# A change to a kernel

A Trainium2 kernel in raw Bass. Each change is traced through the code before it is run; then its result is given, and at the end why.

## The inputs

From the reference program:

~~~python
kernel_name = 'mk_flamingo_gated_d2_seqx_r8_927d6c'
~~~

The reference program's inputs, by name, type and shape:

~~~text
x: float32 [2, 512, 128]
ctx_1024: float32 [2, 154, 128]
g_xattn: float32 [2]
g_ffn: float32 [2]
L0_xattn_Wq: float32 [128, 1024]
L0_xattn_Wk: float32 [128, 1024]
L0_xattn_Wv: float32 [128, 1024]
L0_xattn_Wo: float32 [1024, 128]
L0_xattn_bo: float32 [128]
L0_xattn_q_gamma: float32 [64]
L0_xattn_q_beta: float32 [64]
L0_xattn_k_gamma: float32 [64]
L0_xattn_k_beta: float32 [64]
L0_ffn_w_router: float32 [8, 128]
L0_ffn_w_gate: float32 [256, 128]
L0_ffn_w_down: float32 [8, 128, 256]
L1_xattn_fm_w: float32 [8, 8]
L1_xattn_fm_b: float32 [8]
L1_xattn_fc_w: float32 [128, 256]
L1_xattn_fc_b: float32 [128]
L1_ffn_Wr: float32 [128, 8]
L1_ffn_br: float32 [8]
L1_ffn_W1: float32 [8, 128, 512]
L1_ffn_b1: float32 [8, 512]
L1_ffn_W2: float32 [8, 512, 128]
L1_ffn_b2: float32 [8, 128]
~~~

## The kernel

This version passes the check below. Parts that the changes do not touch are left out, as marked.

~~~python
from contextlib import ExitStack
import numpy as np
import concourse.bass as bass
from concourse import mybir
ALU = mybir.AluOpType
ACT = mybir.ActivationFunctionType
AX = mybir.AxisListType
F32 = mybir.dt.float32
F16 = mybir.dt.float16
BF16 = mybir.dt.bfloat16
U32 = mybir.dt.uint32
P = 128
B, N, D = 2, 512, 128
M = 154
KA, KC, KCP = 128, 26, 32
KW = KA + KCP
TB = N // P
T = B * TB
NH, HD = 16, 64
G = 4
NG = NH // G
GT = B * NG
EPS = 1e-5
E0, F0, CAP = 8, 256, 160
E1, F1 = 8, 512
HC1 = F1 // P
FD = 16
R1 = 32
NB = (N * B + E1 * (P - 1)) // P
WS = 64.0
ROWW = 2 * D + 1
ROW = {}
# ... lines 33 to 37 left out
ROWS = _at
def build(nc, x_d, out_d, rows_d, ident_d, tri_d, ctx_d, wq_d, wk_d, wv_d, wo_d, cols_d, fmq_d, unused_d,
          wgate_d, wdown_d, wrouter_d, fcw_d, wr_d, w1_d, b1_d, w2_d, b2_d):
    with ExitStack() as ctx:
        def sb(name, shape, dt=F32):
            return ctx.enter_context(nc.sbuf_tensor(name, shape, dt))
        def sem(name):
            return ctx.enter_context(nc.semaphore(name))
# ... lines 46 to 50 left out
        eh = sb("eh", [P, 2, G + 1, N], F16)
        el = sb("el", [P, 2, G + 1, N], F16)
        e_flat = e32[:].rearrange("p a b -> p (a b)")
        eh_flat = eh[:].rearrange("p z a b -> p (z a b)").bitcast(F32)
# ... lines 55 to 61 left out
        wkm = stage[:, 4096:5120]
        cols = sb("cols", [P, 6 + T])
        fbias = sb("fbias", [P, 2])
        def row(name):
            a, b = ROW[name]
            return rows[:, a:b]
        ident16 = sb("ident16", [P, P], F16)
        identb = sb("identb", [P, P], BF16)
        big = sb("big", [P, 4 * 2048 + T * NH * P], F16)
        ctxT = sb("ctxT", [P, 2 * B, P])
        th = sb("th", [P, 4])
# ... lines 73 to 82 left out
        km = work[:, 0:4096].rearrange("p (c h a d) -> p c h a d", c=2, h=NH, a=2)
        kT = sb("kT", [P, 2, B, NH, KW], F16)
        qn = work[:, 6144:8192].rearrange("p (z h d) -> p z h d", z=2, h=NH)
        qs = big[:, 4 * 2048:].rearrange("p (t h a d) -> p t h a d", t=T, h=NH, a=2)
        qT = sb("qT", [P, 3, G, N], F16)
        va_flat, vc_flat = (sb(n, [P, 2 * B * NH * HD], F16) for n in ("va", "vc"))
        va = va_flat[:].rearrange("p (v b h d) -> p v b h d", v=2, b=B, h=NH)
        mx0 = sb("mx0", [P, 2, TB, R1], F16)
        mx0T = sb("mx0T", [P, 2, N // G], F16)
        ones16 = sb("ones16", [P, R1], F16)
        onesblk = sb("onesblk", [P, P], F16)
        kf = e_flat[:, 0:2 * G * KW].rearrange("p (z h k) -> p z h k", z=2, h=G)
        vcb0 = vc_flat[:, 0:2 * GT * 2 * P].rearrange("p (v i a n) -> p v i a n", v=2, i=GT, a=2)
        o0 = work[:, 0:GT * 2 * N].rearrange("p (i a n) -> p i a n", i=GT, a=2)
        norm = big[:, 0:2048].bitcast(F32)
        s0T, s0R = norm[:, 0:N].rearrange("p (i r) -> p i r", r=R1), norm[:, N:2 * N]
        rs0 = sb("rs0", [P, N // R1])
        obo = sb("obo", [P, 2, D])
        wrt = sb("wrt", [P, 2, 8])
        b1c = sb("b1c", [P, E1, HC1])
        b2s = sb("b2s", [E1, D])
        trib = sb("trib", [P, P], BF16)
        onesb = sb("onesb", [P, P], BF16)
        wgs = sb("wgs", [P, 2, F0], F16)
        gt = sb("gt", [P, 8, T, 8])
        g1 = sb("g1", [P, 4, T])
        g8 = sb("g8", [P, 2, T, 8])
        gi = sb("gi", [P, T, 8], U32)
        maskb = sb("maskb", [P, T, 8], BF16)
        qs_flat = big[:, 4 * 2048:]
        wdf, wgf = stage[:, 0:2048], stage[:, 2048:2304]
        fmq = stage[:, 2560:3072].rearrange("p (g j r) -> p g j r", g=NG, j=G)
        fcw = stage[:, 4096:4608].rearrange("p (g n) -> p g n", g=NG)
        wds = qs_flat[:, 4096:8192].rearrange("p (v c n) -> p v c n", v=2, c=2)
        hs = work[:, 0:2048].rearrange("p (c n) -> p c n", c=2)
        hh0 = work[:, 2048:4096].bitcast(F16).rearrange("p (c v n) -> p c v n", c=2, v=2)
        part = work[:, 4096:4096 + 2 * D].rearrange("p (z d) -> p z d", z=2)
        ctx2 = ctxT[:].rearrange("p c k -> p (c k)")
        zv = work[:, 7168:7680].rearrange("p (b c h d) -> p b c h d", b=B, c=2, h=NH)
# ... lines 122 to 129 left out
              el[:].rearrange("p z a b -> p (z a b)").bitcast(F32).rearrange("p (j n) -> p j n", j=G + 1))
        o1 = work[:, 0:GT * N].rearrange("p (i n) -> p i n", i=GT)
        spare = qT[:].rearrange("p z j n -> p (z j n)").bitcast(F32)
        mx1 = spare[:, 0:256].rearrange("p (z t r) -> p z t r", z=2, t=TB)
        mxT = spare[:, 256:512].rearrange("p (z n) -> p z n", z=2)
        u1 = spare[:, 512:1024].rearrange("p (i r) -> p i r", r=R1)
        u2 = spare[:, 1024:1536].rearrange("p (i r) -> p i r", r=R1)
        kc = spare[:, 1536:2560].rearrange("p (i n) -> p i n", i=GT)
        rs1 = sb("rs1", [P, N // R1])
        w1f = stage[:, 0:2048].rearrange("p (z v n) -> p z v n", z=2, v=2)
        w1s = big[:, 0:E1 * 2048].rearrange("p (e v n) -> p e v n", e=E1, v=2)
        kT_flat = kT[:].rearrange("p w b h k -> p (w b h k)")
        xs_rows = work[:, 0:NB * ROWW].rearrange("p (b d) -> p b d", b=NB)
        ys_rows = work[:, NB * ROWW:NB * (ROWW + D)].rearrange("p (b d) -> p b d", b=NB)
        xsT = kT_flat[:, 0:2 * NB * P].rearrange("p (v n) -> p v n", v=2)
        hT = kT_flat[:, 2 * NB * P:2 * NB * P + 4 * 2 * F1].rearrange("p (z v n) -> p z v n", z=4, v=2)
        h32 = stage[:, 1024:3072].rearrange("p (z n) -> p z n", z=4)
        ids_i = sb("ids_i", [P, NB], U32)
        oh8 = sb("oh8", [E1, NB], F16)
        b2hl = sb("b2hl", [E1, 2, D], F16)
        e8 = sb("e8", [P, 6, 8])
        e88 = sb("e88", [P, 8, 8])
        slots = sb("slots", [P, T])
        slots_i = sb("slots_i", [P, T], U32)
        bexp = sb("bexp", [P, 2, NB])
        bexp_i = sb("bexp_i", [1, NB], U32)
        boh = sb("boh", [P, NB, E1])
        b1w = e_flat[:, 2 * T * D:2 * T * D + NB * HC1 * E1].rearrange("p (b c e) -> p b c e", b=NB, c=HC1)
        b1s = sb("b1s", [P, NB, HC1])
        slot16 = sb("slot16", [P, 2 * 512], F16)
        xt = eh_flat[:, 0:T * D].bitcast(F16).rearrange("p (v t d) -> p v t d", v=2, t=T)
        picks = tuple(f.bitcast(F16).rearrange("p (t n) -> p t n", t=T)
                      for f in (el[:].rearrange("p z a b -> p (z a b)").bitcast(F32)[:, 0:T * 256], work[:, 6144:8192]))
        xs_d = nc.dram_tensor("sorted_tokens", (NB * P, ROWW), F32, kind="Internal").ap()
        ps = ctx.enter_context(nc.psum_tensor("ps", [P, 8, 512], F32))
        dma = {n: sem("ld_" + n) for n in ("x", "rows", "ident", "tri", "ctx", "wq", "wk", "wv",
                                           "wo", "small", "wdown", "wgate", "fcw", "fmq")}
        dma_e = [sem(f"ld_expert{r}") for r in range(2)]
# ... lines 168 to 204 left out
        s_oh = sem("block_expert_rows")
        s_b2 = sem("b2_split")
# ... lines 207 to 264 left out
        s_mz = sem("maxima_table_zeroed")
# ... lines 266 to 284 left out
        def hi_by_dve(b):
            return b % 3 == 2
        def hi_done(b):
            return sum(hi_by_dve(i) == hi_by_dve(b) for i in range(b + 1))
        JOBS = (("kv", 0), ("kv", 1), ("q", 0), ("q", 1), ("q", 2), ("q", 3), ("kv", 2), ("kv", 3),
                ("q", 4), ("q", 5), ("q", 6), ("q", 7))
        NJ = len(JOBS)
        KTJOB = (3, 4, 5, 6, 9, 10, 11, 12)
        PROJ = []
# ... lines 294 to 300 left out
        def tail_values(part, b, j):
            lo = R1 * j
            return vcb0[lo:lo + KC, part, NG * b:NG * b + NG, :, lo:lo + R1]
        def tail_of(pv, j):
            return pv.rearrange("p (g j) (a d) -> p g j a d", j=G, a=2)[R1 * j:R1 * j + KC, :, j]
        def job_of(what, i):
            return JOBS.index(("q" if what == "q" else "kv", i))
        def pair(n):
            b = 2 * (n % 3)
            return ps[:, b:b + 2, :]
        def pair_of(what, i):
            return pair(PROJ.index((what, i)))
        q_stack = qs.rearrange("p t h a d -> p t h (a d)")
        def busy(pe, bank, n):
            for _ in range(n):
                pe.matmul(ps[:, bank, :], ident16[:], ident16[:].unsqueeze(1).to_broadcast([P, N // P, P]), start=True, stop=True)
        def groups():
            return range(-2, GT + 1)
        def where(g, j):
            return G * g + j, g // NG, G * (g % NG) + j
        def q_bank(g, half):
            return 4 if g == 0 and half else 5
        SLOTS = (0, 1, 2, G, 3)
        SL = len(SLOTS)
        def s_bank(n):
            return 2 + n % 2
# ... lines 327 to 375 left out
            def summed(g):
                pe.wait_ge(s_el, SL * (g + 1))
                if g:
                    pe.wait_ge(s_st, g)
                for part, e in enumerate((eh, el)):
                    for j in range(G):
                        pe.matmul(ps[R1 * j:R1 * j + R1, 4, :], ones16[:], e[:, g % 2, j, :], start=(part == 0), stop=False,
                                  tile_position=(0, R1 * j))
                for part, e in enumerate((eh, el)):
                    last = pe.matmul(ps[:, 4, :], onesblk[:], e[:, g % 2, G, :], start=False, stop=(part == 1))
                last.then_inc(s_pv, 1)
# ... lines 387 to 401 left out
            def projected(t, out, groups):
                for g in groups:
                    for half in range(2):
                        last = pe.matmul(out, o0[:, g, half, (t % TB) * P:(t % TB + 1) * P],
                                         wo[:, (2 * (g % NG) + half) * P:(2 * (g % NG) + half + 1) * P],
                                         start=(g % NG == 0 and half == 0), stop=(g % NG == NG - 1 and half == 1))
                return last
# ... lines 409 to 461 left out
        def queries_out(eng, g, half):
            o = ps[:, q_bank(g, half), :].bitcast(F16).rearrange("p (u n) -> p u n", u=2)
            dst = qT[:, g % 3, 2 * half:2 * half + 2, :]
            eng.wait_ge(s_qt, 2 * g + half + 1)
            if half == 1:
                eng.activation(dst, o, ACT.Copy).then_inc(s_qea, 1)
            else:
                eng.tensor_copy(dst, o).then_inc(s_qed, 1)
        def maxima_to_stacks(sp, g):
            sp.wait_ge(s_mt, g + 1)
            for q in range(P // R1):
                sp.dma_start(qT[P - 1:P, g % 3, :, :].rearrange("p j (t q n) -> p (j t) q n", t=TB, q=P // R1)[:, :, q, :],
                             mx0T[R1 * q:R1 * q + G, g % 2, :].rearrange("p (t n) -> p t n", n=R1)).then_inc(s_md[g % 2], 16)
# ... lines 475 to 491 left out
        def attention_pool(pool, beside):
            for g in range(GT):
                for n, slot in enumerate(SLOTS):
                    pool.wait_ge(s_eh, SL * g + n + 1)
                    if g >= 2:
                        pool.wait_ge(s_pv, 3 * (g - 1))
                    pool.tensor_tensor(el[:, g % 2, slot, :], e32[:, slot, :], eh[:, g % 2, slot, :],
                                       ALU.subtract).then_inc(s_el, 1)
                beside(g)
        def attention_dve(dve, link, midway):
            def maxima(g, heads):
                for j in heads:
                    i = G * g + j
                    if j == 0 and g >= 2:
                        dve.wait_ge(s_mt, g - 1)
                    for half in range(2):
                        dve.wait_ge(s_s1, 2 * i + half + 1)
                        dve.tensor_reduce(mx0[:, g % 2, 2 * half:2 * half + 2, j],
                                          ps[:, half, 0:2 * M].rearrange("p (u m) -> p u m", u=2),
                                          AX.X, ALU.max).then_inc(s_mx, 1)
            def maxima_transposed(g):
                dve.wait_ge(s_mx, 2 * G * (g + 1))
                if g >= 2:
                    dve.wait_ge(s_md[g % 2], 64 * (g // 2))
                dve.transpose(mx0T[:, g % 2, :], mx0[:, g % 2].rearrange("p t r -> p (t r)")).then_inc(s_mt, 1)
# ... lines 517 to 542 left out
        def z_bank(g):
            return 5 if g == 1 else 4
        def max_bank(n, u):
            return u if n in (0, 2, 4, 6) else 6 + u
        def max_bank_read(n, u):
            return 2 * (n - (2 if n < 2 * TB else 1)) + u + 1
        def query_features(pe, g):
            if g == 0:
                pe.wait_ge(s_xf, 5)
                pe.wait_ge(dma["fcw"], 16)
            if g == NG:
                pe.wait_ge(s_xf, 6)
            if g == 2:
                pe.wait_ge(s_fq, 1)
            if g >= 3:
                pe.wait_ge(s_ebc, g - 2)
            pe.matmul(ps[:, z_bank(g), :], fmq[:, g % NG].rearrange("p j r -> p (j r)"),
                      xnT[:, N * (g // NG):N * (g // NG) + N], start=True, stop=True).then_inc(s_zq, 1)
        def features_pe(pe):
            def scores_for_max(g, t):
                if t == 0:
                    pe.wait_ge(s_fq, g + 1)
                    if g == 0:
                        pe.wait_ge(s_yw, 2 * T - 2)
                for u in range(2):
                    if g or t >= 2:
                        pe.wait_ge(s_mxb, max_bank_read(TB * g + t, u))
                    lo, hi = 2 * R1 * u, 2 * R1 * u + 2 * R1
                    pe.matmul(ps[:, max_bank(TB * g + t, u), 0:2 * M], qT1[lo:hi, g, t * P:t * P + P], kb[lo:hi, g, 2 * u:2 * u + 2, 0:M],
                              start=True, stop=True, tile_position=(lo, 0)).then_inc(s_s1b, 1)
            def scores(g):
                pe.wait_ge(s_mdb[g % 2], 64 * (g // 2 + 1))
                if g == 0:
                    pe.wait_ge(s_mxb, 2 * 6 + 2)
                    pe.wait_ge(s_yw, 2 * T)
                for j in range(G):
                    if g:
                        pe.wait_ge(s_eb, G * (g - 1) + j + 1)
                    lo, hi = R1 * j, R1 * j + R1
                    pe.matmul(ps[:, j, :], kb[lo:hi, g, j, 0:KA], qT1[lo:hi, g, :], start=True, stop=True,
                              tile_position=(lo, 0)).then_inc(s_sb, 1)
            def scores_c(g):
                pe.wait_ge(s_kc, 1)
                if g:
                    pe.wait_ge(s_ebc, g)
                if g == GT - 2:
                    pe.wait_ge(s_x, 3)
                pe.matmul(ps[:, 4, :], kc[:, g, :], qT1[:, g, :], start=True, stop=True).then_inc(s_sbc, 1)
            def times_values(g):
                b, h = g // NG, G * (g % NG)
                if g == 0:
                    pe.wait_ge(s_fv, 10)
                    pe.wait_ge(s_vz, 5)
                    pe.wait_ge(s_xf, 6)
                else:
                    pe.wait_ge(s_ut, g)
                for j in range(G):
                    pe.wait_ge(s_eb, G * g + j + 1)
                    pe.matmul(ps[R1 * j:R1 * j + R1, 5, :], va1[:, b, h + j, :], e1[g % 2][:, j, :], start=True, stop=False,
                              tile_position=(0, R1 * j))
            def times_tail_values(g):
                pe.wait_ge(s_ebc, g + 1)
                pe.matmul(ps[:, 5, :], vcb[:, g // NG, g % NG, :], e1[g % 2][:, G, :], start=False, stop=True)\
                    .then_inc(s_u1, 1)
            def projected(t, out, groups):
                for g in groups:
                    last = pe.matmul(out, o1[:, g, (t % TB) * P:(t % TB + 1) * P], fcw[:, g % NG],
                                     start=(g % NG == 0), stop=(g % NG == NG - 1))
                return last
# ... lines 612 to 652 left out
        def maxima_to_rows(sp, g):
            sp.wait_ge(s_mtb, g + 1)
            for q in range(P // R1):
                sp.dma_start(qT1[0:P:R1, g, :].rearrange("p (t q n) -> p t q n", t=TB, q=P // R1)[:, :, q, :],
                             mxT[R1 * q:R1 * q + G, g % 2, :].rearrange("p (t n) -> p t n", t=TB)).then_inc(s_mdb[g % 2], 16)
        def features_act(act, beside, first, late):
            def query_features(g):
                act.wait_ge(s_zq, g + 1)
                act.activation(qT1[:, g, :], ps[:, z_bank(g), :], ACT.Exp, bias=fbias[:, 0:1],
                               scale=cols[:, 0:1]).then_inc(s_fq, 1)
            for g in range(3):
                query_features(g)
# ... lines 665 to 680 left out
        def features_max(dve, g):
# ... lines 682 to 685 left out
            for t in range(TB):
                for u in range(2):
                    dve.wait_ge(s_s1b, 2 * (TB * g + t) + u + 1)
                    dve.tensor_reduce(mx1[:, g % 2, t, 2 * u:2 * u + 2],
                                      ps[:, max_bank(TB * g + t, u), 0:2 * M].rearrange("p (j m) -> p j m", j=2),
                                      AX.X, ALU.max, negate=True).then_inc(s_mxb, 1)
            dve.wait_ge(s_mxb, 2 * TB * (g + 1))
            if g >= 2:
# ... lines 694 to 696 left out
            def weighted(g):
                dve.wait_ge(s_u1, g + 1)
                dve.transpose(u1.rearrange("p i r -> p (i r)"), ps[:, 5, :]).then_inc(s_ut, 1)
                dve.wait_ge(s_ut, g + 1)
                link(dve.reciprocal(rs1[:], u1[:, :, FD]))
                link(dve.tensor_tensor(u2[:, :, 0:FD], u1[:, :, 0:FD], rs1[:].unsqueeze(2).to_broadcast([P, N // R1, FD]),
                                       ALU.mult))
                dve.transpose(o1[:, g, :], u2.rearrange("p i r -> p (i r)")).then_inc(s_o1, 1)
# ... lines 705 to 712 left out
        def ln_count(k, u):
            return 2 * k + u if k else 1
        def ln_tiles(k, u):
            return range(TB * u, TB * u + TB) if k else range(T)
        def ln_bank(k, u):
            return 5 if (k, u) == (2, 1) else 6 + u
        def ln_pe(pe, k, u):
            for t in ln_tiles(k, u):
                pe.wait_ge(s_xn, T * k + t + 1)
                pe.transpose(ps[:, ln_bank(k, t // TB), (t % 4) * P:(t % 4 + 1) * P], pay[:, t, 0:D] if k == 3 else xn[:, t, :],
                             ident[:]).then_inc(s_xt, 1)
        def halves(ap):
            return (ap[:, 0:N], ap[:, N:2 * N])
        def ln_act(act, k, u):
            act.wait_ge(s_xt, T * k + TB * (u + 1))
            act.activation(halves(xnT if k else xnT0)[u], ps[:, ln_bank(k, u), :], ACT.Copy).then_inc(s_xf, 1)
            if k == 1:
                act.activation(halves(xh[:, 0, :])[u], ps[:, 6 + u, :], ACT.Copy).then_inc(s_xhi, 1)
        def ln_dve(dve, u):
            dve.wait_ge(s_xhi, u + 1)
            dve.tensor_tensor(halves(xh[:, 1, :])[u], ps[:, 6 + u, :], halves(xh[:, 0, :])[u],
                              ALU.subtract).then_inc(s_xlo, 1)
        def router_pe(pe, k, u):
            pe.wait_ge(dma["small"], 5 * 16)
            pe.wait_ge(s_xf, 4 * k + 2 + u + 1)
            for t in ln_tiles(1, u):
                last = pe.matmul(ps[:, 5, t * 8:t * 8 + 8], xnT[:, t * P:t * P + P], wrt[:, k, :], start=True, stop=True)
            if u:
                last.then_inc(s_rt, 1)
        LG, EX, GA, MA, MB, KM, CO, TM = range(8)
        def wide(ap):
            return ap.unsqueeze(2).to_broadcast([P, T, 8])
        def iota():
            return rows[:, ROW["iota"][0]:ROW["iota"][1]].unsqueeze(1).to_broadcast([P, T, 8])
        def gates_dve(dve, k, link, beside_max=None, beside_index=None):
            dve.wait_ge(s_rt, k + 1)
            lp = ps[:, 5, 0:T * 8].rearrange("p (t e) -> p t e", t=T)
# ... lines 750 to 753 left out
            link(dve.tensor_reduce(g1[:, 0, :], lp, AX.X, ALU.max))
            dve.tensor_tensor(gt[:, LG], lp, wide(g1[:, 0, :]), ALU.subtract).then_inc(s_gm, 1)
            dve.wait_ge(s_ge, k + 1)
            link(dve.tensor_reduce(g1[:, 1, :], gt[:, EX], AX.X, ALU.add))
# ... lines 758 to 764 left out
                def chosen(out):
                    return dve.scalar_tensor_tensor(out=out, in0=iota(), scalar=-8.0, in1=wide(g1[:, 3, :]), op0=ALU.add,
                                                    op1=ALU.is_equal)
# ... lines 768 to 786 left out
        def gates_act(act, k):
            act.wait_ge(s_gm, k + 1)
            act.activation(gt[:, EX], gt[:, LG], ACT.Exp).then_inc(s_ge, 1)
        block = ctx.enter_context(nc.Block())
        @block.sync
        def _(sp):
# ... lines 793 to 811 left out
            for e in range(E1):
# ... lines 813 to 816 left out
                sp.dma_start(w1f[:, e % 2, 0, :], w1_d[e]).then_inc(dma_e[e % 2], 16)
                sp.dma_start(w1f[:, e % 2, 1, :].rearrange("p (c d) -> p c d", c=HC1), w2_d[e]).then_inc(dma_e[e % 2], 16)
            sp.wait_ge(s_sc[0], 16 * TB)
            sp.wait_ge(s_sc[1], 16 * TB)
            def load(q, lo, hi, landed):
                b0, b1 = 4 * q, min(4 * q + 4, NB)
                sp.dma_start(xs_rows[:, b0:b1, lo:hi], xs_d[b0 * P:b1 * P, lo:hi].rearrange("(b p) d -> p b d", p=P))\
                  .then_inc(landed[q], 16)
# ... lines 825 to 831 left out
        def heads(ap):
            return ap.rearrange("p (h d) -> p h d", d=HD)
        def bc(ap, shape, axis):
            return ap.unsqueeze(axis).to_broadcast(shape)
        @block.vector
        def _(dve):
            links = [0]
            reciprocals = [0]
            def link(ins, to=None):
                if to is not None:
                    reciprocals[0] += 1
                    ins.then_inc(to, 1)
                    dve.wait_ge(to, reciprocals[0])
                    return
                links[0] += 1
                ins.then_inc(s_dve, 1)
                dve.wait_ge(s_dve, links[0])
            def rsqrt_newton(y, v, t):
                link(dve.tensor_tensor(t, y, y, ALU.mult))
                link(dve.scalar_tensor_tensor(out=t, in0=t, scalar=-0.5, in1=v, op0=ALU.mult, op1=ALU.mult))
                return dve.scalar_tensor_tensor(out=y, in0=t, scalar=1.5, in1=y, op0=ALU.add, op1=ALU.mult)
            def residual(k, u):
                dve.wait_ge(s_wo, T * k + TB * (u + 1))
                dve.wait_ge(s_bo, 2 * k + 2)
                xs = x[:, TB * u:TB * u + TB, :]
                added = ps[:, 0:TB, 0:D] if u else ps[:, 5 - k, :].rearrange("p (t d) -> p t d", t=TB)
                dve.scalar_tensor_tensor(out=xs, in0=added,
                                         scalar=th[:, k:k + 1], in1=xs, op0=ALU.mult, op1=ALU.add).then_inc(s_x, 1)
                dve.wait_ge(s_x, 2 * k + u + 1)
                statistics_of(range(TB * u, TB * u + TB))
            def statistics_of(tiles):
                for t in tiles:
                    i = dve.bn_stats(st[:, t, :], x[:, t, :])
                link(i)
                for t in tiles:
                    i = dve.bn_aggr(mv[:, t, :], st[:, t, :])
                i.then_inc(s_mv, 1)
            def ln_variance(k, u):
                a, c = ln_tiles(k, u)[0], ln_tiles(k, u)[-1] + 1
                dve.wait_ge(s_mv, ln_count(k, u))
                dve.tensor_scalar(lnv[:, 0, a:c], mv[:, a:c, 1], 1.0, EPS, ALU.mult, ALU.add).then_inc(s_lv, 1)
            def ln_scale(k, u):
                a, c = ln_tiles(k, u)[0], ln_tiles(k, u)[-1] + 1
                dve.wait_ge(s_ly, ln_count(k, u))
                link(rsqrt_newton(lnv[:, 1, a:c], lnv[:, 0, a:c], lnv[:, 2, a:c]))
                for t in ln_tiles(k, u):
                    dve.tensor_scalar(pay[:, t, 0:D] if k == 3 else xn[:, t, :], x[:, t, :], mv[:, t, 0:1], lnv[:, 1, t:t + 1],
                                      ALU.subtract, ALU.mult).then_inc(s_xn, 1)
            def minus_means(w, i):
                link(dve.tensor_reduce(hmean[:, i, :], heads(w), AX.X, ALU.add, negate=True))
                return dve.tensor_scalar(hmean[:, i, :], hmean[:, i, :], 1.0 / HD, None, ALU.mult)
# ... lines 883 to 888 left out
            L = HD - 1
# ... lines 890 to 907 left out
            def counted(ins):
                links[0] += 1
                ins.then_inc(s_dve, 1)
                return links[0]
# ... lines 912 to 919 left out
                def summed(half):
                    dve.wait_ge(s_sqr, 2 * n + half + 1)
                    hs = slice(half * NH // 2, (half + 1) * NH // 2)
                    return dve.tensor_reduce(dst[:, hs], heads(sq[:, n % 2, :])[:, hs, :], AX.X, ALU.add)
# ... lines 924 to 998 left out
            def hidden_lo(u):
                for c in range(2):
                    dve.wait_ge(s_h0, 2 * u + c + 1)
                    dve.tensor_tensor(hh0[:, c, 1, u * N:u * N + N], hs[:, c, u * N:u * N + N],
                                      hh0[:, c, 0, u * N:u * N + N], ALU.subtract).then_inc(s_l0, 1)
            gates_dve(dve, 0, link, None, lambda: hidden_lo(0))
            hidden_lo(1)
# ... lines 1006 to 1015 left out
            def after(count):
                dve.wait_ge(s_dve, count)
# ... lines 1018 to 1066 left out
            def midway():
                residual(1, 0)
                ln_variance(3, 0)
                ln_scale(3, 0)
# ... lines 1071 to 1074 left out
            for u in range(2):
                dve.wait_ge(s_th, u + 1)
                tiles = slice(TB * u, TB * u + TB)
                dve.tensor_tensor(xt[:, 1, tiles], pay[:, tiles, 0:D], xt[:, 0, tiles], ALU.subtract).then_inc(s_tl, 1)
            gates_dve(dve, 1, link)
            dve.wait_ge(s_cum, 2)
            cum = ps[:, 4, 0:T * 8].rearrange("p (t e) -> p t e", t=T)
            total = ps[:, 4, T * 8:T * 8 + 8]
            NBL, FIRST, BASE, END = range(4)
            def w8(ap, axis):
                return ap.unsqueeze(axis).to_broadcast([P, 8, 8])
            link(dve.tensor_tensor(e88[:], w8(total, 2), w8(row("k128"), 1), ALU.is_gt))
            link(dve.tensor_reduce(e8[:, NBL], e88[:], AX.X, ALU.add))
            link(dve.tensor_tensor(e88[:], w8(e8[:, NBL], 1), row("before").rearrange("p (a b) -> p a b", a=8), ALU.mult))
            link(dve.tensor_reduce(e8[:, FIRST], e88[:], AX.X, ALU.add))
            dve.tensor_tensor(e8[:, END], e8[:, FIRST], e8[:, NBL], ALU.add)
            link(dve.tensor_scalar(e8[:, BASE], e8[:, FIRST], float(P), -1.0, ALU.mult, ALU.add))
            link(dve.tensor_tensor(gt[:, TM], cum, e8[:, BASE].unsqueeze(1).to_broadcast([P, T, 8]), ALU.add))
            link(dve.tensor_tensor(gt[:, TM], gt[:, TM], gt[:, MA], ALU.mult))
            link(dve.tensor_reduce(slots[:], gt[:, TM], AX.X, ALU.add))
            dve.tensor_copy(slots_i[:], slots[:]).then_inc(s_sl, 1)
            def picks_of(q):
                for t in range(T):
                    dve.tensor_scalar(picks[q][:, t, :], slot16[:, 512 * q:512 * q + 512], slots[:, t:t + 1], None,
                                      ALU.is_equal).then_inc(s_pk, 1)
            dve.wait_ge(s_si, 1)
            picks_of(0)
            link(dve.tensor_tensor(boh[:], row("block").unsqueeze(2).to_broadcast([P, NB, E1]),
                                   e8[:, END].unsqueeze(1).to_broadcast([P, NB, E1]), ALU.is_ge))
            link(dve.tensor_reduce(bexp[:, 0], boh[:], AX.X, ALU.add))
            link(dve.tensor_scalar(bexp[:, 1], bexp[:, 0], float(E1 - 1), None, ALU.min))
            dve.tensor_copy(bexp_i[:], bexp[0:1, 1]).then_inc(s_be, 1)
            dve.tensor_scalar(oh8[:], bexp[0:E1, 1], cols[0:E1, 4:5], None, ALU.is_equal).then_inc(s_oh, 1)
            picks_of(1)
            link(dve.tensor_tensor(boh[:], row("iota").unsqueeze(1).to_broadcast([P, NB, E1]),
                                   bexp[:, 1].unsqueeze(2).to_broadcast([P, NB, E1]), ALU.is_equal))
            dve.wait_ge(dma["small"], 5 * 16)
            for c in range(HC1):
                last = dve.tensor_tensor(b1w[:, :, c, :], boh[:], b1c[:, :, c].unsqueeze(1).to_broadcast([P, NB, E1]), ALU.mult)
            link(last)
            dve.tensor_reduce(b1s[:].rearrange("p b c -> p (b c)"), b1w.rearrange("p b c e -> p (b c) e"),
                              AX.X, ALU.add).then_inc(s_b1, 1)
            def tokens_lo(q):
                b0, b1 = 4 * q, min(4 * q + 4, NB)
                dve.wait_ge(s_bh, q + 1)
                dve.tensor_tensor(xsT[:, 1, b0 * P:b1 * P], ps[:, 6 + q % 2, 0:(b1 - b0) * P], xsT[:, 0, b0 * P:b1 * P],
                                  ALU.subtract).then_inc(s_bl, 1)
            tokens_lo(0)
            tokens_lo(1)
            for b in range(NB + 2):
                if b in (6, 7):
                    tokens_lo(b - 4)
                if b < NB:
                    if b >= 4:
                        dve.wait_ge(s_y1, b - 3)
                    if hi_by_dve(b):
                        dve.wait_ge(s_h1, HC1 * (b + 1))
                        dve.tensor_copy(hT[:, b % 4, 0, :], h32[:, b % 4, :]).then_inc(s_h1d, 1)
                        dve.wait_ge(s_h1d, hi_done(b))
                    else:
                        dve.wait_ge(s_h1h, hi_done(b))
                    dve.tensor_tensor(hT[:, b % 4, 1, :], h32[:, b % 4, :], hT[:, b % 4, 0, :], ALU.subtract)\
                       .then_inc(s_h1l, 1)
                if b >= 2:
# ... lines 1139 to 1149 left out
        def _(pool):
            pool.memset(qs[:, :, :, 0, HD - 1:HD], 1.0).then_inc(s_ones, 1)
            pool.memset(qs[:, :, :, 1, HD - 1:HD], 0.0).then_inc(s_ones, 1)
            pool.memset(vc_flat[:].bitcast(F32), 0.0).then_inc(s_vz0, 1)
            def cast(dst, src):
                return pool.tensor_scalar(dst, src, 1.0, 0.0, ALU.mult, ALU.add)
            pool.wait_ge(dma["ident"], 16)
            cast(ident16[:], ident[:]).then_inc(s_cst, 1)
            cast(identb[:], ident[:]).then_inc(s_cst, 1)
            pool.wait_ge(s_wc, 1)
            pool.wait_ge(s_beta, 1)
            pool.tensor_tensor(heads(wkm), heads(wk), bc(co[:, 0, :], [P, NH, HD], 1), ALU.mult).then_inc(s_wkm, 1)
            pool.wait_ge(s_wkm, 1)
            pool.tensor_tensor(heads(wkm)[:, :, 0:HD - 1], heads(wkm)[:, :, 0:HD - 1],
                               heads(wkm)[:, :, HD - 1:HD].to_broadcast([P, NH, HD - 1]),
                               ALU.subtract).then_inc(s_wkm, 1)
            pool.wait_ge(dma["tri"], 16)
            cast(trib[:], tri).then_inc(s_cst, 1)
            pool.memset(onesb[:], 1.0).then_inc(s_cst, 1)
            pool.wait_ge(dma["small"], 5 * 16)
            cast(pay[:, :, 2 * D], cols[:, 6:6 + T]).then_inc(s_id, 1)
            cast(b2hl[:, 0, :], b2s[:]).then_inc(s_b2, 1)
            pool.wait_ge(s_b2, 1)
            pool.tensor_tensor(b2hl[:, 1, :], b2s[:], b2hl[:, 0, :], ALU.subtract).then_inc(s_b2, 1)
            pool.memset(mx0[:].rearrange("p z t r -> p (z t r)").bitcast(F32), 0.0).then_inc(s_mz, 1)
            pool.memset(ones16[:], 1.0).then_inc(s_vz0, 1)
            pool.memset(onesblk[:], 0.0).then_inc(s_vz0, 1)
            pool.wait_ge(s_vz0, 3)
            for j in range(G):
                pool.memset(onesblk[R1 * j:R1 * j + KC, R1 * j:R1 * j + R1], 1.0).then_inc(s_vz0, 1)
                pool.wait_ge(s_vz0, 4 + j)
            pool.wait_ge(s_wc, 2)
            pool.tensor_tensor(heads(wq), heads(wq), bc(hmean[:, 1, :], [P, NH, HD], 2), ALU.add).then_inc(s_wc, 1)
            pool.memset(km[:, :, :, 1, HD - 1:HD], 0.0).then_inc(s_ones, 1)
            for n in range(NJ + 2):
                if 0 <= n - 1 < NJ and JOBS[n - 1][0] == "kv":
                    c = JOBS[n - 1][1]
                    pool.wait_ge(s_km, 2 * (c + 1))
                    if c == 2:
                        pool.wait_ge(s_kt, NG)
                    cast(km[:, c % 2, :, 1, 0:HD - 1], km[:, c % 2, :, 0, 0:HD - 1]).then_inc(s_km2, 1)
                if 0 <= n - 2 < NJ and JOBS[n - 2][0] == "q":
                    t = JOBS[n - 2][1]
                    pool.wait_ge(s_qh, t + 1)
                    for h in range(0, NH, G):
                        last = pool.tensor_tensor(qs[:, t, h:h + G, 1, 0:HD - 1], qn[:, t % 2, h:h + G, 0:HD - 1],
                                                  qs[:, t, h:h + G, 0, 0:HD - 1], ALU.subtract)
                    last.then_inc(s_ql, 1)
                if n in KTJOB:
# ... lines 1199 to 1202 left out
                    for j in range(0, G, 2):
                        last = pool.tensor_tensor(kT[:, 1, b, h + j:h + j + 2, :], kf[:, g % 2, j:j + 2, :],
                                                  kT[:, 0, b, h + j:h + j + 2, :], ALU.subtract)
                    last.then_inc(s_kl, 1)
            def beside0(g):
                if g == 3:
# ... lines 1209 to 1211 left out
                    pool.wait_ge(s_bo, 1)
                    pool.tensor_tensor(x[:], x[:], obo[:, 0, :].unsqueeze(1).to_broadcast([P, T, D]),
                                       ALU.add).then_inc(s_bo, 1)
                if g == 0:
                    pool.wait_ge(dma["wgate"], 16)
                    scaled(wgf)
                    link(cast(wgs[:, 0, :], wgf))
                    pool.tensor_tensor(wgs[:, 1, :], wgf, wgs[:, 0, :], ALU.subtract).then_inc(s_wg, 1)
                if g == 1:
                    pool.wait_ge(dma["wdown"], 16)
# ... lines 1222 to 1234 left out
            def link(ins):
                links[0] += 1
                ins.then_inc(s_pool, 1)
                pool.wait_ge(s_pool, links[0])
            wd_hi, wd_lo = (wds[:, w].rearrange("p c n -> p (c n)") for w in range(2))
            def scaled(w):
                link(pool.tensor_scalar(w, w, WS, 0.0, ALU.mult, ALU.add))
            def zeroed(b):
                pool.wait_ge(s_s2, SL * NG * (b + 1))
                pool.wait_ge(s_mx, 2 * G * NG * (b + 1))
                for w in range(2):
                    last = pool.memset(kT[:, w, b].rearrange("p h k -> p (h k)").bitcast(F32), 0.0)
                link(last)
# ... lines 1248 to 1264 left out
            pool.wait_ge(s_bo, 3)
            pool.tensor_tensor(x[:], x[:], obo[:, 1, :].unsqueeze(1).to_broadcast([P, T, D]), ALU.add).then_inc(s_bo, 1)
            def weights_lo(e):
                pool.wait_ge(s_wh, e + 1)
                for v in range(2):
                    pool.tensor_tensor(w1s[:, e, 1, 512 * v:512 * v + 512], w1f[:, e % 2, v, :],
                                       w1s[:, e, 0, 512 * v:512 * v + 512], ALU.subtract).then_inc(s_wl, 1)
            pool.tensor_tensor(slot16[:].rearrange("p (b r) -> p b r", b=8), row("k128").unsqueeze(2).to_broadcast([P, 8, P]),
                               row("place").unsqueeze(1).to_broadcast([P, 8, P]), ALU.add).then_inc(s_si, 1)
            for e in range(E1):
                weights_lo(e)
# ... lines 1276 to 1278 left out
            for t in range(T):
                pool.indirect_dma_start(out=xs_d, out_offset=bass.IndirectOffsetOnAxis(ap=slots_i[:, t:t + 1], axis=0),
                                        in_=pay[:, t, :], in_offset=None).then_inc(s_sc[t // TB], 16)
            def scattered(b):
                pool.wait_ge(s_ye, b + 1)
                if b % 4 == 0:
                    pool.wait_ge(s_ii, b // 4 + 1)
                pool.indirect_dma_start(out=out_d, out_offset=bass.IndirectOffsetOnAxis(
                    ap=ids_i[:, b:b + 1], axis=0), in_=ys_rows[:, b, :], in_offset=None, bounds_check=B * N - 1, oob_is_err=False)\
                    .then_inc(s_fin, 16)
# ... lines 1289 to 1291 left out
        def _(act):
            links = [0]
            def link(ins):
                links[0] += 1
                ins.then_inc(s_act, 1)
                act.wait_ge(s_act, links[0])
            def rsqrt_first(y, v):
                link(act.activation(y, v, ACT.Ln))
                return act.activation(y, y, ACT.Exp, scale=-0.5)
            def inverse(k, u):
                a, c = ln_tiles(k, u)[0], ln_tiles(k, u)[-1] + 1
                act.wait_ge(s_lv, ln_count(k, u))
                rsqrt_first(lnv[:, 1, a:c], lnv[:, 0, a:c]).then_inc(s_ly, 1)
# ... lines 1305 to 1371 left out
            def key_features(r):
                i0, i1 = 3 * r, min(3 * r + 3, GT)
                act.wait_ge(s_zk, r + 1)
                for j in range(G):
                    lo, hi = R1 * j, R1 * j + R1
                    act.activation(kb[lo:hi, i0:i1, j, 0:M],
                                   ps[lo:hi, 6 + r % 2, 0:(i1 - i0) * M].rearrange("p (i m) -> p i m", m=M), ACT.Exp,
                                   bias=fbias[lo:hi, 1:2], scale=cols[lo:hi, 0:1]).then_inc(s_fk, 1)
            key_features(0)
            act.wait_ge(s_zb, 1)
# ... lines 1382 to 1394 left out
            def weights_hi(e):
                act.wait_ge(dma_e[e % 2], 32 * (e // 2 + 1))
                act.activation(w1s[:, e, 0, :], w1f[:, e % 2].rearrange("p v n -> p (v n)"), ACT.Copy).then_inc(s_wh, 1)
            features_act(act, weights_hi, lambda: inverse(2, 1), lambda: inverse(3, 0))
            def tokens_split(u):
                act.wait_ge(s_xn, T * 3 + TB * (u + 1))
                tiles = slice(TB * u, TB * u + TB)
                act.activation(xt[:, 0, tiles], pay[:, tiles, 0:D], ACT.Copy).then_inc(s_th, 1)
# ... lines 1403 to 1410 left out
            def tokens_hi(q):
                b0, b1 = 4 * q, min(4 * q + 4, NB)
                act.wait_ge(s_bt, q + 1)
                act.activation(xsT[:, 0, b0 * P:b1 * P], ps[:, 6 + q % 2, 0:(b1 - b0) * P], ACT.Copy).then_inc(s_bh, 1)
# ... lines 1415 to 1417 left out
            for b in range(NB):
# ... lines 1419 to 1424 left out
                if not hi_by_dve(b):
                    act.wait_ge(s_h1, HC1 * (b + 1))
                    if b >= 4:
                        act.wait_ge(s_y1, b - 3)
# ... lines 1429 to 1432 left out
        def _(pe):
# ... lines 1434 to 1436 left out
            def project(n, x, w):
                for half in range(2):
                    banks_free(n - 3, half)
                    pe.matmul(pair(n)[:, half, :], x, w[:, half * 512:half * 512 + 512], start=True, stop=True)\
                        .then_inc(s_proj, 1)
# ... lines 1442 to 1463 left out
            def banks_free(n, half):
                if n < 0:
                    return
                what, i = PROJ[n]
                if what == "k":
                    pe.wait_ge(s_sqr, 2 * job_of(what, i) + half + 1)
                elif what == "km":
                    pe.wait_ge(s_km, 2 * i + half + 1)
                elif what == "v":
                    pe.wait_ge(s_vl, i + 1)
                else:
                    pe.wait_ge(s_qn, 2 * i + half + 1)
# ... lines 1476 to 1503 left out
            HILO = ((0, 0), (0, 1), (1, 0))
# ... lines 1505 to 1525 left out
            def positions():
                pe.wait_ge(s_mk, 1)
                for t in range(T):
                    for u in range(t + 1):
                        last = pe.matmul(ps[:, 5, t * 8:t * 8 + 8], trib[:] if u == t else onesb[:], maskb[:, u, :],
                                         start=(u == 0), stop=(u == t))
                last.then_inc(s_cum, 1)
            def key_features(r):
                if r == 2:
                    pe.wait_ge(s_fk, G)
                for n, i in enumerate(range(3 * r, min(3 * r + 3, GT))):
                    last = pe.matmul(ps[:, 6 + r % 2, n * M:n * M + M], fmq[:, i % NG].rearrange("p j r -> p (j r)"),
                                     ctx2[:, 2 * P * (i // NG):2 * P * (i // NG) + M], start=True, stop=True)
                last.then_inc(s_zk, 1)
# ... lines 1540 to 1589 left out
            def picked(q):
                for t in range(T):
                    pe.wait_ge(s_pk, T * q + t + 1)
                    for v in range(2):
                        last = pe.matmul(ps[:, 6 + q, :], xt[:, v, t, :], picks[q][:, t, :], start=(t == 0 and v == 0),
                                         stop=(t == T - 1 and v == 1))
                last.then_inc(s_bt, 1)
            pe.wait_ge(s_tl, 2)
            picked(0)
            pe.wait_ge(s_be, 1)
            _, expert = nc.values_load_multi_w_load_instructions(bexp_i[0:1, 0:NB], engines=[pe.engine], min_val=0, max_val=E1 - 1)
            def block_in(q):
                pe.wait_ge(s_xl[q], 16)
                if q >= 2:
                    pe.wait_ge(s_bl, q - 1)
                for b in range(4 * q, min(4 * q + 4, NB)):
                    last = pe.transpose(ps[:, 6 + q % 2, (b % 4) * P:(b % 4 + 1) * P], xs_rows[:, b, 0:D], ident[:])
                last.then_inc(s_bt, 1)
            def block_hidden(b):
                if b >= 2:
                    pe.wait_ge(s_h1, HC1 * (b - 1))
                for c in range(HC1):
                    for i, (v, a) in enumerate(HILO):
                        w = w1s[:, bass.ds(expert[b], 1), v, c * P:(c + 1) * P].rearrange("p a n -> p (a n)")
                        last = pe.matmul(ps[:, b % 2, c * P:(c + 1) * P], w, xsT[:, a, b * P:(b + 1) * P],
                                         start=(i == 0), stop=(i == 2))
                last.then_inc(s_h1p, 1)
            def block_output(b):
                pe.wait_ge(s_h1l, b + 1)
                if b >= 4:
                    pe.wait_ge(s_ye, b - 3)
                y = ps[:, 2 + b % 4, 0:2 * D].rearrange("p (v n) -> p v n", v=2)
                pe.matmul(ps[:, 2 + b % 4, 0:2 * D], oh8[:, b:b + 1].to_broadcast([E1, P]),
                          b2hl[:].rearrange("e v n -> e (v n)"), start=True, stop=False)
                for c in range(HC1):
                    w = w1s[:, bass.ds(expert[b], 1), :, 512 + c * P:512 + (c + 1) * P].rearrange("p a v n -> p (a v) n")
                    for a in ((0, 1) if c == 0 else (1, 0)):
                        last = pe.matmul(y[:, 0:2 - a, :], hT[:, b % 4, a, c * P:(c + 1) * P], w[:, 0:2 - a, :],
                                         start=False, stop=(c == HC1 - 1 and a == 0))
                last.then_inc(s_y1, 1)
            picked(1)
            pe.wait_ge(s_wl, 2 * E1)
            pe.wait_ge(s_oh, 1)
            pe.wait_ge(s_b2, 2)
            for b in range(NB + 2):
                if b < NB:
                    if b % 4 == 0:
                        pe.wait_ge(s_bl, b // 4 + 1)
                    block_hidden(b)
                if b in (4, 5):
                    block_in(b - 2)
                if b >= 2:
                    block_output(b - 2)
NAMES = ("rows", "ident", "tri", "ctx", "wq", "wk", "wv", "wo", "cols", "fmq", "unused", "wgate", "wdown", "wrouter",
         "fcw", "wr", "w1", "b1", "w2", "b2")
def laid_out(i):
    f = {k: np.asarray(v) for k, v in i.items()}
    row = np.zeros((1, ROWS), np.float32)
    for name, v in (("bo", f["L0_xattn_bo"]), ("gq", f["L0_xattn_q_gamma"]), ("bq", f["L0_xattn_q_beta"]),
                    ("gk", f["L0_xattn_k_gamma"]), ("bk", f["L0_xattn_k_beta"]), ("gx", f["g_xattn"]),
                    ("gf", f["g_ffn"]), ("fmb", np.tile(f["L1_xattn_fm_b"], NH)), ("fcb", f["L1_xattn_fc_b"]),
                    ("br", f["L1_ffn_br"]), ("iota", np.arange(8)), ("k128", P * np.arange(8)),
                    ("before", np.tril(np.ones((8, 8)), -1).reshape(-1)), ("block", np.arange(NB)), ("place", np.arange(P))):
        row[0, ROW[name][0]:ROW[name][1]] = v
    c = f["ctx_1024"]
    tiles = []
    for b in range(B):
        tiles.append(c[b, :KA])
        tiles += [np.concatenate([c[b, KA:M], c[b, :KCP - KC]])] * G
    fmq = np.zeros((NH, 8, NG, G, R1), np.float32)
    for h in range(NH):
        for at in (FD, FD + 8):
            fmq[h, :, h // G, h % G, at:at + 8] = f["L1_xattn_fm_w"].T
    fcw = np.zeros((G, R1, NG, D), np.float32)
    fcw[:, 0:FD] = f["L1_xattn_fc_w"].T.reshape(NG, G, FD, D).transpose(1, 2, 0, 3)
    cols = np.zeros((G, R1, 6 + T), np.float32)
    cols[0, 0:E1, 4] = np.arange(E1)
    cols[:, :, 6:] = np.arange(B * N).reshape(T, G, R1).transpose(1, 2, 0)
    unused = np.zeros((P, ROWW), np.float32)
    unused[:, 2 * D] = B * N + np.arange(P)
    cols[:, FD:FD + 8, 0], cols[:, FD + 8:R1, 0] = 1.0, -1.0
    cols[:, FD:R1, 1] = np.tile(f["L1_xattn_fm_b"], 2)
    cols[:, 0:FD, 2] = cols[:, 1:FD, 3] = -200.0
    return {
        "x": f["x"].reshape(B * N, D), "rows": row, "ident": np.eye(P, dtype=np.float32),
        "tri": np.triu(np.ones((P, P), np.float32)),
        "ctx": np.concatenate(tiles).T.reshape(D, 2 * B, P),
        "wq": f["L0_xattn_Wq"], "wk": f["L0_xattn_Wk"], "wv": f["L0_xattn_Wv"], "wo": f["L0_xattn_Wo"].reshape(NG, G, 2, R1, D).transpose(1, 3, 0, 2, 4).reshape(P, NG * 2 * D),
        "cols": cols.reshape(P, 6 + T), "unused": unused, "fmq": fmq.reshape(P, NG, G, R1), "wgate": f["L0_ffn_w_gate"].T,
        "wdown": f["L0_ffn_w_down"].transpose(2, 0, 1).reshape(2, P, E0 * D).transpose(1, 0, 2),
        "wrouter": f["L0_ffn_w_router"].T, "fcw": fcw.reshape(P, NG, D),
        "wr": f["L1_ffn_Wr"], "w1": f["L1_ffn_W1"], "b1": f["L1_ffn_b1"].reshape(E1, HC1, P).transpose(2, 0, 1),
        "w2": f["L1_ffn_W2"].reshape(E1, HC1, P, D).transpose(0, 2, 1, 3), "b2": f["L1_ffn_b2"],
    }
def kernel(**inputs):
    from concourse import bacc
    from concourse.bass_utils import run_bass_kernel_spmd
    nc = bacc.Bacc("TRN2", target_bir_lowering=False, num_devices=1)
    arrays = {k: np.ascontiguousarray(v) for k, v in laid_out(inputs).items()}
    aps = {k: nc.dram_tensor(k + "_in", v.shape, mybir.dt.from_np(v.dtype), kind="ExternalInput").ap()
           for k, v in arrays.items()}
    out = nc.dram_tensor("out", (B * N, D), F32, kind="ExternalOutput").ap()
    build(nc, aps["x"], out, *[aps[k] for k in NAMES])
    r = run_bass_kernel_spmd(nc, [{k + "_in": v for k, v in arrays.items()}], core_ids=[0])
    return r.results[0]["out"].reshape(B, N, D)
~~~

## The check

Each version is built for the chip and then run in the instruction-level simulator with its race detector on. The run must end, and the outputs must be finite and agree with the reference within bounds. A version can fail by a data race, a semaphore race, a deadlock, NaN or inf, wrong values, a read of memory that it has not written, or a refusal by the build. The simulator fills memory that was never written with NaN and refuses most reads of bytes that still belong to an earlier tile.

## Change 1, to the kernel above

~~~diff
--- before.py
+++ after.py
@@ -100,7 +100,7 @@
         obo = sb("obo", [P, 2, D])
         wrt = sb("wrt", [P, 2, 8])
         b1c = sb("b1c", [P, E1, HC1])
-        b2s = sb("b2s", [E1, D])
+        b2s = sb("b2s", [R1 + E1, D])
         trib = sb("trib", [P, P], BF16)
         onesb = sb("onesb", [P, P], BF16)
         wgs = sb("wgs", [P, 2, F0], F16)
@@ -145,8 +145,8 @@
         hT = kT_flat[:, 2 * NB * P:2 * NB * P + 4 * 2 * F1].rearrange("p (z v n) -> p z v n", z=4, v=2)
         h32 = stage[:, 1024:3072].rearrange("p (z n) -> p z n", z=4)
         ids_i = sb("ids_i", [P, NB], U32)
-        oh8 = sb("oh8", [E1, NB], F16)
-        b2hl = sb("b2hl", [E1, 2, D], F16)
+        oh8 = sb("oh8", [R1 + E1, NB], F16)
+        b2hl = sb("b2hl", [R1 + E1, D], F16)
         e8 = sb("e8", [P, 6, 8])
         e88 = sb("e88", [P, 8, 8])
         slots = sb("slots", [P, T])
@@ -1104,7 +1104,7 @@
             link(dve.tensor_reduce(bexp[:, 0], boh[:], AX.X, ALU.add))
             link(dve.tensor_scalar(bexp[:, 1], bexp[:, 0], float(E1 - 1), None, ALU.min))
             dve.tensor_copy(bexp_i[:], bexp[0:1, 1]).then_inc(s_be, 1)
-            dve.tensor_scalar(oh8[:], bexp[0:E1, 1], cols[0:E1, 4:5], None, ALU.is_equal).then_inc(s_oh, 1)
+            dve.tensor_scalar(oh8[:], bexp[0:R1 + E1, 1], cols[0:R1 + E1, 4:5], None, ALU.is_equal).then_inc(s_oh, 1)
             picks_of(1)
             link(dve.tensor_tensor(boh[:], row("iota").unsqueeze(1).to_broadcast([P, NB, E1]),
                                    bexp[:, 1].unsqueeze(2).to_broadcast([P, NB, E1]), ALU.is_equal))
@@ -1168,9 +1168,10 @@
             pool.memset(onesb[:], 1.0).then_inc(s_cst, 1)
             pool.wait_ge(dma["small"], 5 * 16)
             cast(pay[:, :, 2 * D], cols[:, 6:6 + T]).then_inc(s_id, 1)
-            cast(b2hl[:, 0, :], b2s[:]).then_inc(s_b2, 1)
+            cast(b2hl[:], b2s[:]).then_inc(s_b2, 1)
             pool.wait_ge(s_b2, 1)
-            pool.tensor_tensor(b2hl[:, 1, :], b2s[:], b2hl[:, 0, :], ALU.subtract).then_inc(s_b2, 1)
+            pool.tensor_tensor(b2hl[R1:R1 + E1, :], b2s[R1:R1 + E1, :], b2hl[R1:R1 + E1, :], ALU.subtract).then_inc(s_b2, 1)
+            pool.wait_ge(s_b2, 2)
             pool.memset(mx0[:].rearrange("p z t r -> p (z t r)").bitcast(F32), 0.0).then_inc(s_mz, 1)
             pool.memset(ones16[:], 1.0).then_inc(s_vz0, 1)
             pool.memset(onesblk[:], 0.0).then_inc(s_vz0, 1)
@@ -1619,13 +1620,13 @@
                 if b >= 4:
                     pe.wait_ge(s_ye, b - 3)
                 y = ps[:, 2 + b % 4, 0:2 * D].rearrange("p (v n) -> p v n", v=2)
-                pe.matmul(ps[:, 2 + b % 4, 0:2 * D], oh8[:, b:b + 1].to_broadcast([E1, P]),
-                          b2hl[:].rearrange("e v n -> e (v n)"), start=True, stop=False)
                 for c in range(HC1):
                     w = w1s[:, bass.ds(expert[b], 1), :, 512 + c * P:512 + (c + 1) * P].rearrange("p a v n -> p (a v) n")
                     for a in ((0, 1) if c == 0 else (1, 0)):
                         last = pe.matmul(y[:, 0:2 - a, :], hT[:, b % 4, a, c * P:(c + 1) * P], w[:, 0:2 - a, :],
-                                         start=False, stop=(c == HC1 - 1 and a == 0))
+                                         start=(c == 0 and a == 0), stop=(c == HC1 - 1 and a == 0))
+                        if c == 0 and a == 0:
+                            pe.matmul(y[:, 0], oh8[:, b:b + 1].to_broadcast([R1 + E1, P]), b2hl[:], start=False, stop=False)
                 last.then_inc(s_y1, 1)
             picked(1)
             pe.wait_ge(s_wl, 2 * E1)
@@ -1663,7 +1664,10 @@
     fcw = np.zeros((G, R1, NG, D), np.float32)
     fcw[:, 0:FD] = f["L1_xattn_fc_w"].T.reshape(NG, G, FD, D).transpose(1, 2, 0, 3)
     cols = np.zeros((G, R1, 6 + T), np.float32)
-    cols[0, 0:E1, 4] = np.arange(E1)
+    cols[:, :, 4] = -1.0
+    cols[0:2, 0:E1, 4] = np.arange(E1)
+    b2 = np.zeros((R1 + E1, D), np.float32)
+    b2[0:E1] = b2[R1:] = f["L1_ffn_b2"]
     cols[:, :, 6:] = np.arange(B * N).reshape(T, G, R1).transpose(1, 2, 0)
     unused = np.zeros((P, ROWW), np.float32)
     unused[:, 2 * D] = B * N + np.arange(P)
@@ -1679,7 +1683,7 @@
         "wdown": f["L0_ffn_w_down"].transpose(2, 0, 1).reshape(2, P, E0 * D).transpose(1, 0, 2),
         "wrouter": f["L0_ffn_w_router"].T, "fcw": fcw.reshape(P, NG, D),
         "wr": f["L1_ffn_Wr"], "w1": f["L1_ffn_W1"], "b1": f["L1_ffn_b1"].reshape(E1, HC1, P).transpose(2, 0, 1),
-        "w2": f["L1_ffn_W2"].reshape(E1, HC1, P, D).transpose(0, 2, 1, 3), "b2": f["L1_ffn_b2"],
+        "w2": f["L1_ffn_W2"].reshape(E1, HC1, P, D).transpose(0, 2, 1, 3), "b2": b2,
     }
 def kernel(**inputs):
     from concourse import bacc
~~~

### Trace

1. The diff, hunk by hunk.
- `b2s`: from [8, 128] to [40, 128] F32.
- `oh8`: from [8, NB] to [40, NB] F16. `b2hl`: from [8, 2, 128] to [40, 128] F16.
- DVE: the `oh8` compare covers partitions 0..39 of `bexp[:, 1]` and `cols[:, 4:5]`, with `s_oh` unchanged.
- Pool: the cast covers all of `b2hl`; the subtraction works in place on partitions 32..39; a `pool.wait_ge(s_b2, 2)` is added.
- PE `block_output`: the bias matmul moves from first place to after the (c=0, a=0) product, writes only `y[:, 0]`, and start=True moves to that product. Banks 2 + b % 4.
- Host: column 4 of `cols` is -1 except on two groups of eight rows; `b2` becomes a (40, 128) array holding the bias twice.

2. Host arrays. `cols` has shape (G, R1, 6 + T) and is reshaped to P rows, so row = 32 * group + r. `cols[:, :, 4] = -1.0` fills the column, then `cols[0:2, 0:E1, 4] = np.arange(E1)` sets rows 0..7 and 32..39 to 0..7. Later stores go to columns 6 and up, 0, 1, 2 and 3, so column 4 stays. `b2[0:E1] = b2[R1:] = f["L1_ffn_b2"]`: the slice `b2[32:]` of 40 rows has 8 rows, matching E1. Rows 8..31 are zeros, not uninitialised. Could another reader have relied on zeros in column 4? The printed readers of `cols` take columns 0, 4 and 6 onward; none takes column 4 except the `oh8` compare.

3. The load of `b2s`. Its DMA is among the left-out sync lines. The tensor and the DRAM array both grow to (40, 128), so a whole-tensor load stays matched, and 40 rows include the zero rows. The diff leaves that line and the count `5 * 16` alone. Pool waits `dma["small"], 5 * 16` before it casts `b2s`. For `cols`, the same wait precedes Pool's `cols[:, 6:6 + T]` read.

4. Space. Per partition, `b2s` stays at 512 bytes, `oh8` stays at 2 * NB, and `b2hl` falls from 2 * 128 * 2 = 512 to 256 bytes. More partitions cost nothing per partition. The total falls by 256 bytes, a multiple of 4, so later 4-byte views keep their alignment.

5. Pool split. Is the in-place subtraction ordered after the cast?
`cast(b2hl[:], b2s[:]).then_inc(s_b2, 1)` brings `s_b2` to 1, `pool.wait_ge(s_b2, 1)` follows, then the `tensor_tensor` on [32:40] reads `b2s[32:40]` and the F16 hi of `b2hl[32:40]` and writes the same elements. The Trainium skill's GPSIMD page warns that consecutive Pool instructions are not a barrier between cores; here a semaphore wait stands between the two. Partitions 32..39 belong to one core in both. Reading and writing element by element at identical addresses and dtype leaves no overlap by a shift. Result: rows 0..7 hold hi, 8..31 zero, 32..39 hold b2 - hi. The subtraction raises `s_b2` to 2.

6. The added wait. `pool.wait_ge(s_b2, 2)` sits right after the only second increment, issued earlier on the same queue with nothing further to wait for, so it is met. PE's `pe.wait_ge(s_b2, 2)` needs both increments and the two are serialised, so no other mix of increments satisfies it. Operands are SBUF only, which GpSimd may touch.

7. DVE compare. `bexp` is [P, 2, NB], and `bexp[:, 1]` is written on all 128 partitions by the linked `tensor_scalar` with min, so partitions 8..39 are written. `link` waits on `s_dve` before the `tensor_copy` and the compare. The value is one expert index b per block, the same on every partition only if `e8[:, END]` is: it comes from `total`, a PSUM region that the `onesb` and `trib` products broadcast over rows. Is partition 32..39's value equal to that of 0..7? Later code uses `bexp[:, 1]` with `boh[:]` on all 128 partitions to choose per-partition `b1`, so replication is required there already, and `k128` and `before` are per-partition rows read on every partition. With expert 5: rows 5 and 37 give 1, every other row 0, and the -1 rows never match 0..7. The operands start at partition 0, so one quadrant start serves both inputs and the output.

8. Bias matmul operands. Stationary `oh8[:, b:b + 1].to_broadcast([40, 128])`, K = 40, M = 128; moving `b2hl[:]`, 40 x 128 F16; output `y[:, 0]`, 128 x 128 F32 in one bank. K agrees on both sides, both start at partition 0, and N = 128 is under 512. The sum over K is hi[expert] + lo[expert] + zeros, and all 40 rows of both operands are written, so no NaN times zero appears. Before the first read PE has waited on `s_oh` 1 and `s_b2` 2.

9. PSUM flags, block b = 0, bank 2.
- c=0, a=0: `y[:, 0:2, :]`, 256 columns, start=True; bits cleared over the bank, columns 0..255 overwritten with h_hi * (w_hi, w_lo).
- bias: columns 0..127, start=False; bits set, so it adds.
- c=0, a=1: `y[:, 0:1, :]`, adds h_lo * w_hi.
- c=1..3: order (1, 0), all start=False, adding; at c=3, a=0 stop=True.
Could the first trip of another c set start again? `start=(c == 0 and a == 0)` is true once. Columns 128..255 receive their first write with start=True and are then added to by the a=0 products of c=1..3. By the Trainium skill's PSUM page a clear bit overwrites and a set bit adds, and M = 128 covers all four quadrants, so no stale partition joins in.

10. Middle and last trips. Block 4 reuses bank 2 and waits `s_ye >= 1` first; block 5 bank 3 waits `s_ye >= 2`; block NB-1 waits `s_ye >= NB-4`. These waits stand above all products, including the new first one. `last` is bound only by the expert products, so `last.then_inc(s_y1, 1)` sits on c=3, a=0, the last issued. The PE page says matmuls complete in program order, so the bias product, inside the group, is also done.

11. Row tiles. Does K = 40 between two K = 128 products risk a bank conflict between row tiles? The K = 40 product starts at row 0 and occupies rows the full-height products also use. It is not a separate, disjoint row tile able to run beside them, and `s_y1` covers all of them before a reader enters the bank.

12. Arithmetic meaning. Before, column half 0 took bias hi and half 1 bias lo. Half 0 also holds h_hi*w_hi + h_lo*w_hi and half 1 h_hi*w_lo, all unscaled: `weights_lo` is a plain subtraction. The output must therefore be half 0 plus half 1; the combining lines are left out in part, yet the halves' contents require the sum. Moving bias lo to half 0 leaves that sum unchanged up to F32 rounding.

13. Weighing. No fault was found. The riskiest new access is the 40-row bias product: its rows 8..31 are closed by the host zeros with the full-tensor cast, and by the -1 column. Its place after the start=True product is closed by `start=(c == 0 and a == 0)`. What remains is the unseen load of `b2s`. The forecast is a pass.

Verdict before the run: it passes the check (chance of passing: 94 in 100).

### Result

The version passed the check.

## Why change 1 passed

A near version failed with a data race:

~~~text
RaceCondition: Serialization hazard (Pool instruction with Q7 core 0 writing SBUF partitions 32-47 then Pool instruction with Q7 core 2 writing SBUF partitions 32-47): the earlier instruction is Pool instruction #17 and engine Pool is only synchronized with Pool instructions through #16 when the current instruction issues; two Q7 cores both reading, or both writing, the same 16 SBUF partitions at the same time can corrupt data and hang the Pool engine (seen on trn2 hardware). Make the Pool engine wait for the earlier instruction's completion before it issues the current one.
Earlier instruction:
[cut]
~~~

From that version to this one:

~~~diff
--- before.py
+++ after.py
@@ -1172,4 +1172,5 @@
             pool.wait_ge(s_b2, 1)
             pool.tensor_tensor(b2hl[R1:R1 + E1, :], b2s[R1:R1 + E1, :], b2hl[R1:R1 + E1, :], ALU.subtract).then_inc(s_b2, 1)
+            pool.wait_ge(s_b2, 2)
             pool.memset(mx0[:].rearrange("p z t r -> p (z t r)").bitcast(F32), 0.0).then_inc(s_mz, 1)
             pool.memset(ones16[:], 1.0).then_inc(s_vz0, 1)
~~~

The change could most easily have broken on Pool, right after the new in-place subtraction. `pool.tensor_tensor(b2hl[R1:R1 + E1, :], ...)` starts at partition 32, so counting cores from the operand's start, core 0 handles partitions 32 to 39. The next Pool instruction is the memset of `mx0`, a [P, ...] tensor that starts at partition 0, so there core 2 writes partitions 32 to 47. Two different Q7 cores would then write the same 16 SBUF partitions, even though `b2hl` and `mx0` share no bytes.

`pool.wait_ge(s_b2, 2)` keeps it right: the subtraction makes the second increment, so the memset issues only after it has completed. The near version lacks exactly that line. Its message names core 0 then core 2, both writing partitions 32-47, with Pool synchronized only through #16 and the earlier instruction #17. That the pair is this subtraction and the `mx0` memset is likely, since the listing is cut, but the only differing line sits between them.

The rule comes from the message. The old subtraction started at partition 0, so its core numbering matched the memset's.

On the other side, `pool.wait_ge(s_b2, 1)` separates the cast, where core 2 handles partitions 32 to 39, from the subtraction.

On a chip. No chip run of this version is shown, and a pass in the simulator leaves that open.

The trace in hindsight. The forecast was right, but the trace missed why the added wait matters. Step 6 showed only that the wait is met and that PE's count is sound; it never asked what the wait separates.

Step 5 is false in "Partitions 32..39 belong to one core in both": the cast starts at partition 0 and uses core 2, the subtraction starts at 32 and uses core 0. The wait it quotes still orders them.

Step 13 named the 40-row bias product as the riskiest access; the message points to Pool. Steps 3 and 12 rested on left-out lines, the `b2s` load and the combining of halves; the pass settles both for the simulator. Step 7 is unsupported where it says that the `onesb` and `trib` products broadcast `total` over rows: a product with the triangular `trib` differs from row to row, and the printed `positions` writes bank 5 while `total` is read from bank 4. Its conclusion rests on the later use of `bexp[:, 1]` on all 128 partitions.

To carry over. When a Pool instruction's operands move to a nonzero start partition, recount its Q7 cores from that start and check for a completion wait against the neighbouring Pool instructions on the same partitions, even where they touch different tensors.
